# # MoE routed tiles: moving the wait for `y_read` ahead of the row-id copy on the GpSimd queue, with the row-load gate moved there

A Trainium2 kernel in raw Bass, reviewed for correctness before it was run.

## The reference

~~~python
import numpy as np
import jax
import jax.numpy as jnp
def _softmax(x, axis=-1):
    return jax.nn.softmax(x, axis=axis)
def _gelu(x):
    return jax.nn.gelu(x, approximate=True)
def _silu(x):
    return jax.nn.silu(x)
def _sigmoid(x):
    return jax.nn.sigmoid(x)
def _layernorm(x, axis=-1, eps=1e-05):
    m = jnp.mean(x, axis=axis, keepdims=True)
    v = jnp.var(x, axis=axis, keepdims=True)
    return (x - m) / jnp.sqrt(v + eps)
def _scatter_add(tgt, idx, src, axis=0):
    return tgt.at[idx].add(src)
def _segment_sum(src, seg, n):
    return jax.ops.segment_sum(src, seg, n)
kernel_name = 'mk_seq_preln_d1_jaxref_r4_0d9228'
def setup_inputs(seed: int=0):
    np.random.seed(seed)
    _w = jnp.asarray
    def _L0_attn_setup():
        import jax, jax.numpy as jnp
        import numpy as np
        BASE_FREQUENCY = 10000.0
        LRP = 17
        MIN_L = 1.0 - LRP / 100.0
        SDT_L = (BASE_FREQUENCY - MIN_L * BASE_FREQUENCY) * 2.0
        ARM_ATTENTION = 2.0
        HEADS_DIM = 64
        def _nrope(xs, base, angle_range):
            N, T, d = xs.shape
            half = d // 2
            inv_freq = base ** (-jnp.arange(half, dtype=jnp.float32) / half)
            pos = jnp.arange(T, dtype=jnp.float32)
            scale = angle_range / jnp.maximum(T - 1, 1)
            ang = pos[:, None] * inv_freq[None, :] * scale
            cos, sin = (jnp.cos(ang), jnp.sin(ang))
            x1, x2 = (xs[..., :half], xs[..., half:])
            return jnp.concatenate([x1 * cos - x2 * sin, x1 * sin + x2 * cos], axis=-1)
        key = jax.random.key(seed)
        ks = jax.random.split(key, 9)
        B, T, E = (4, 256, 256)
        x = jax.random.normal(ks[0], (B, T, E), dtype=jnp.float32)
        def w(k):
            return jax.random.normal(k, (E, E), dtype=jnp.float32) * 0.02
        z = jnp.zeros((E,), dtype=jnp.float32)
        return {'x': x, 'Wq': w(ks[1]), 'bq': z, 'Wk': w(ks[2]), 'bk': z, 'Wv': w(ks[3]), 'bv': z, 'Wo': w(ks[4]), 'bo': z, 'nrope_freq': jnp.zeros((1,), dtype=jnp.float32)}
    _L0_attn_in = _L0_attn_setup()
    def _L0_ffn_setup():
        import jax, jax.numpy as jnp
        import numpy as np
        B, T, D = (4, 1024, 256)
        E = 8
        TOP_K = 2
        FFN = 768
        HALF = FFN // 2
        def _kaiming_uniform(key, shape, fan_in):
            bound = 1.0 / np.sqrt(fan_in)
            return jax.random.uniform(key, shape, jnp.float32, -bound, bound)
        key = jax.random.key(seed)
        ks = jax.random.split(key, 7)
        x = jax.random.normal(ks[0], (B, T, D), jnp.float32)
        gate_w = _kaiming_uniform(ks[1], (E, D), D) * 0.01
        w_up = _kaiming_uniform(ks[2], (E, FFN, D), D)
        w_down = _kaiming_uniform(ks[3], (E, D, HALF), HALF)
        sg_gate = _kaiming_uniform(ks[4], (HALF, D), D)
        sg_up = _kaiming_uniform(ks[5], (HALF, D), D)
        sg_down = _kaiming_uniform(ks[6], (D, HALF), HALF)
        return {'x': x, 'gate_w': gate_w, 'w_up': w_up, 'w_down': w_down, 'sg_gate': sg_gate, 'sg_up': sg_up, 'sg_down': sg_down}
    _L0_ffn_in = _L0_ffn_setup()
    _d = {'L0_attn_x': _L0_attn_in['x'], 'L0_attn_Wq': _L0_attn_in['Wq'], 'L0_attn_bq': _L0_attn_in['bq'], 'L0_attn_Wk': _L0_attn_in['Wk'], 'L0_attn_bk': _L0_attn_in['bk'], 'L0_attn_Wv': _L0_attn_in['Wv'], 'L0_attn_bv': _L0_attn_in['bv'], 'L0_attn_Wo': _L0_attn_in['Wo'], 'L0_attn_bo': _L0_attn_in['bo'], 'L0_attn_nrope_freq': _L0_attn_in['nrope_freq'], 'L0_ffn_gate_w': _L0_ffn_in['gate_w'], 'L0_ffn_w_up': _L0_ffn_in['w_up'], 'L0_ffn_w_down': _L0_ffn_in['w_down'], 'L0_ffn_sg_gate': _L0_ffn_in['sg_gate'], 'L0_ffn_sg_up': _L0_ffn_in['sg_up'], 'L0_ffn_sg_down': _L0_ffn_in['sg_down']}
    _x0 = _d['L0_attn_x']
    _d['L0_attn_x'] = jax.random.normal(jax.random.fold_in(jax.random.key(seed), 1), (2, 2048, 256), dtype=_x0.dtype)
    del _x0
    return _d
def reference(L0_attn_x, L0_attn_Wq, L0_attn_bq, L0_attn_Wk, L0_attn_bk, L0_attn_Wv, L0_attn_bv, L0_attn_Wo, L0_attn_bo, L0_attn_nrope_freq, L0_ffn_gate_w, L0_ffn_w_up, L0_ffn_w_down, L0_ffn_sg_gate, L0_ffn_sg_up, L0_ffn_sg_down):
    def _L0_attn_ref(x, Wq, bq, Wk, bk, Wv, bv, Wo, bo, nrope_freq):
        import jax, jax.numpy as jnp
        import numpy as np
        BASE_FREQUENCY = 10000.0
        LRP = 17
        MIN_L = 1.0 - LRP / 100.0
        SDT_L = (BASE_FREQUENCY - MIN_L * BASE_FREQUENCY) * 2.0
        ARM_ATTENTION = 2.0
        HEADS_DIM = 64
        def _nrope(xs, base, angle_range):
            N, T, d = xs.shape
            half = d // 2
            inv_freq = base ** (-jnp.arange(half, dtype=jnp.float32) / half)
            pos = jnp.arange(T, dtype=jnp.float32)
            scale = angle_range / jnp.maximum(T - 1, 1)
            ang = pos[:, None] * inv_freq[None, :] * scale
            cos, sin = (jnp.cos(ang), jnp.sin(ang))
            x1, x2 = (xs[..., :half], xs[..., half:])
            return jnp.concatenate([x1 * cos - x2 * sin, x1 * sin + x2 * cos], axis=-1)
        B, T, E = x.shape
        HD = HEADS_DIM
        H = E // HD
        half = HD // 2
        q = (x @ Wq + bq).reshape(B, T, H, HD).transpose(0, 2, 1, 3)
        k = (x @ Wk + bk).reshape(B, T, H, HD).transpose(0, 2, 1, 3)
        v = (x @ Wv + bv).reshape(B, T, H, HD).transpose(0, 2, 1, 3)
        q_content, q_spatial = (q[..., :half], q[..., half:])
        k_content, k_spatial = (k[..., :half], k[..., half:])
        base = jax.nn.sigmoid(nrope_freq[0]) * SDT_L + MIN_L * BASE_FREQUENCY
        rng = ARM_ATTENTION * jnp.pi
        q_spatial = _nrope(q_spatial.reshape(B * H, T, half), base, rng).reshape(B, H, T, half)
        k_spatial = _nrope(k_spatial.reshape(B * H, T, half), base, rng).reshape(B, H, T, half)
        q = jnp.concatenate([q_content, q_spatial], axis=-1)
        k = jnp.concatenate([k_content, k_spatial], axis=-1)
        score = jnp.einsum('bhqd,bhkd->bhqk', q, k) / jnp.sqrt(jnp.float32(HD))
        attn = jax.nn.softmax(score, axis=-1)
        out = jnp.einsum('bhqk,bhkd->bhqd', attn, v)
        out = out.transpose(0, 2, 1, 3).reshape(B, T, E)
        return out @ Wo + bo
    def _L0_ffn_ref(x, gate_w, w_up, w_down, sg_gate, sg_up, sg_down):
        import jax, jax.numpy as jnp
        import numpy as np
        B, T, D = (4, 1024, 256)
        E = 8
        TOP_K = 2
        FFN = 768
        HALF = FFN // 2
        def _kaiming_uniform(key, shape, fan_in):
            bound = 1.0 / np.sqrt(fan_in)
            return jax.random.uniform(key, shape, jnp.float32, -bound, bound)
        b, t, d = x.shape
        xf = x.reshape(b * t, d)
        N = xf.shape[0]
        logits = xf @ gate_w.T
        topk_logits, topk_idx = jax.lax.top_k(logits, TOP_K)
        topk_w = jax.nn.softmax(topk_logits.astype(jnp.float32), axis=-1).astype(x.dtype)
        comb = jnp.zeros((N, E), x.dtype).at[jnp.arange(N)[:, None], topk_idx].add(topk_w)
        wg = w_up[:, :HALF, :]
        wu = w_up[:, HALF:, :]
        out = jnp.zeros_like(xf)
        for e in range(E):
            g = xf @ wg[e].T
            u = xf @ wu[e].T
            y = jax.nn.silu(g) * u @ w_down[e].T
            out = out + comb[:, e:e + 1] * y
        shared = jax.nn.silu(xf @ sg_gate.T) * (xf @ sg_up.T) @ sg_down.T
        return (shared + out).reshape(b, t, d)
    x = L0_attn_x
    x = x + _L0_attn_ref(_layernorm(x, axis=-1), L0_attn_Wq, L0_attn_bq, L0_attn_Wk, L0_attn_bk, L0_attn_Wv, L0_attn_bv, L0_attn_Wo, L0_attn_bo, L0_attn_nrope_freq)
    x = x + _L0_ffn_ref(_layernorm(x, axis=-1), L0_ffn_gate_w, L0_ffn_w_up, L0_ffn_w_down, L0_ffn_sg_gate, L0_ffn_sg_up, L0_ffn_sg_down)
    return x
_drawn_inputs = setup_inputs
def setup_inputs(seed=0):
    import zlib
    import numpy as np
    out = dict(_drawn_inputs(seed))
    spreads = {'L0_attn_bq': (0.0, 0.8),
     'L0_attn_bk': (0.0, 0.8),
     'L0_attn_bv': (0.0, 0.1),
     'L0_attn_bo': (0.0, 0.1)}
    factors = {'L0_attn_Wq': 8.0, 'L0_attn_Wk': 8.0, 'L0_attn_Wv': 8.0}
    for name, (base, spread) in spreads.items():
        noise = np.random.default_rng([zlib.crc32(name.encode()), seed]).standard_normal(out[name].shape)
        drawn = base * np.exp(spread * noise) if base else spread * noise
        out[name] = jnp.asarray(drawn.astype(out[name].dtype))
    for name, factor in factors.items():
        out[name] = (out[name] * factor).astype(out[name].dtype)
    return out
~~~

## The kernel before

This version passed the check below.

Parts that the change does not touch are left out, as marked.

~~~python
import concourse.bass as bass
from concourse import mybir
from contextlib import ExitStack
import numpy as np
def add_ffn_kernel(nc, x, wq, bq, wk, bk, wv, bv, wo, bo, freq, gate_t, experts, out):
    F32, F16, I32, U32 = mybir.dt.float32, mybir.dt.float16, mybir.dt.int32, mybir.dt.uint32
    ALU, ACT, AX = mybir.AluOpType, mybir.ActivationFunctionType, mybir.AxisListType
    ds = bass.ds
    P = 128
    N, D = x.shape
    B, H, HD = 2, 4, 64
    T = N // B
    NT, TB = N // P, T // P
    KD = D // P
    QB = 512
    NQ = T // QB
    NK = T // P
    HP = H // 2
    NBLK = B * NQ * HP
    RH = HD // 4
    EPS = 1e-5
    AHEAD = 1
    ROW = 2 + 2 * D
    GS = 4
    WS = 16.0
    XS_ = 32.0
    NE, FF = 9, 384
    UPW = KD * 2 * FF
    DNW = 3 * D
    EARLY = 6
    CH = 2 * FF
    MT = 256
    SHARED_TILES = N // MT
    S1 = 10
    SLOT_TILES = 2 * N // MT + 7
    SDT = (10000.0 - (1.0 - 17 / 100.0) * 10000.0) * 2.0
    MINB = (1.0 - 17 / 100.0) * 10000.0
    ROT = 2.0 * np.pi / (T - 1)
    ctx = ExitStack()
    with ctx:
        def sb(name, shape, dt):
            return ctx.enter_context(nc.sbuf_tensor(name, shape, dt))
        def sem(name):
            return ctx.enter_context(nc.semaphore(name))
# ... lines 45 to 47 left out
        UPC, DNC = NE * UPW * 2, NE * DNW * 2
# ... lines 49 to 56 left out
        V = wide[:, UP16 + 4 * QK16:].bitcast(F32).rearrange("p (t d) -> p t d", t=TB)
# ... lines 58 to 64 left out
        OT = sb("OT", [P, HP, QB], F32)
# ... lines 66 to 85 left out
        ang = stage[:, 0, 0:TB * RH].rearrange("p (t j) -> p t j", t=TB)
        empty_ids = stage[:, 1, 0:SLOT_TILES * MT // P].bitcast(U32)
        wst = ring[:, 0:KD * 3 * D].rearrange("p (k n) -> p k n", k=KD)
        def slot(base, s, n):
# ... lines 90 to 97 left out
        ktok = [slot(3584, s, 256).bitcast(F16).rearrange("p (h c) -> p h c", h=H) for s in range(2)]
        zt = sb("zt", [P, ROW], F16)
        ids = sb("ids", [P, 2, 2], U32)
        gate = sb("gate", [P, KD, 8], F32)
        tri = sb("tri", [P, P], F16)
        oneh = sb("oneh", [P, P], F16)
        iot = sb("iot", [P, SLOT_TILES + 16 + 8], F32)
        pos = sb("pos", [P, 2, NT], U32)
        wts = sb("wts", [P, 2, NT], F32)
        exid = sb("exid", [P, SLOT_TILES], I32)
        slots = nc.dram_tensor("slots", (SLOT_TILES * MT, ROW), F16, kind="Internal").ap()
        ytok = nc.dram_tensor("ytok", (2 * N + SLOT_TILES * MT, D), F32, kind="Internal").ap()
        qlo = [accp[:, s, 0:128].bitcast(F16).rearrange("p (h c) -> p h c", h=H) for s in range(2)]
        psum = ctx.enter_context(nc.psum_tensor("psum", [P, 8, 512], F32))
# ... lines 112 to 144 left out
        placed = sem("placed"); routed = sem("routed"); w2_in = [sem(f"w2_in{s}") for s in range(4)]; w2h = sem("w2h"); w2l = sem("w2l")
        scat = [sem(f"scat{h}") for h in range(2)]; xr_in = [sem(f"xr_in{s}") for s in range(2)]; xtT = sem("xtT"); xte = sem("xte")
        g_ready = sem("g_ready"); u_ready = sem("u_ready"); silu = sem("silu"); h_ready = sem("h_ready")
        hh_ready = sem("hh_ready"); hl_ready = sem("hl_ready"); y_ready = sem("y_ready"); y_read = sem("y_read")
        y_out = [sem(f"y_out{s}") for s in range(2)]; gat = [sem(f"gat{s}") for s in range(GS)]; ids_set = sem("ids_set"); ids_kept = sem("ids_kept")
        comb1 = sem("comb1"); comb2 = sem("comb2")
        NORM, SPLIT, TURNX, PROJ, SPLITQK, STORE = 5, 4, 3, 2, 1, 0
        def reused(k):
            return not (isinstance(k, int) and k < 2)
        def schedule(e, b, *stages):
            def tick(k):
# ... lines 156 to 169 left out
        def moments(dve, t, c):
# ... lines 171 to 176 left out
            nc.vector.tensor_tensor(dm[:, :], dm[:, :], dm[:, :], ALU.mult).then_inc(mom, 1)
            nc.vector.tensor_scalar(mu, mu, 0.5, None, ALU.mult).then_inc(mom, 1)
            dve.wait_ge(mom, c * 7 + 5)
            nc.vector.scalar_tensor_tensor(out=va, in0=dm[:, :], scalar=D / 4.0, in1=va,
# ... lines 181 to 192 left out
        ROWS = [1, 2, 3, 3, 3, 3, 3, 3, 3, 3, 3, 2, 0, 0, 0, 0]
# ... lines 194 to 196 left out
        def blocks(e, b, prologue, block, last):
            n = b * (NQ * HP)
            prologue(n, b)
            block(n, b, 0, 0, (0, 1), False, None)
            with e.Fori(0, NQ - 1) as q:
                m = b * (2 * NQ - 2) + q * 2
                block(n + q * 2 + 1, b, q, 1, (q + 1, 0), False, m)
                block(n + q * 2 + 2, b, q + 1, 0, (q + 1, 1), True, m + 1)
            block(n + 2 * NQ - 1, b, NQ - 1, 1, None, False, None)
            last(n, b)
        block_ = nc.Block()
        block_.__enter__()
        @block_.sync
        def _(sp):
# ... lines 211 to 219 left out
            for c in range(SLOT_TILES * MT // P // 13):
                sp.dma_start(zrows[c], zt[:, :].unsqueeze(1).broadcast_to([P, 13, ROW])).then_inc(z_out, 16)
            sp.wait_ge(z_out, 16 * 6)
            sp.dma_start(slots[:, 0:2].rearrange("(c p) n -> p c n", p=P),
# ... lines 224 to 235 left out
        def _(pool):
# ... lines 237 to 246 left out
            pool.memset(ones[:, :], 1.0).then_inc(pset, 1)
            pool.memset(mt[:, :, :].rearrange("p a c -> p (a c)").bitcast(U32), 0).then_inc(pset, 1)
            pool.wait_ge(pset, 8)
            pool.memset(K2[HD:P, :, :].rearrange("p a c -> p (a c)").bitcast(U32), 0).then_inc(pset, 1)
            pool.memset(Q2[HD:P, :, :].rearrange("p a c -> p (a c)").bitcast(U32), 0).then_inc(pset, 1)
            pool.wait_ge(pset, 10)
            pool.memset(K2[HD:HD + 1, :, :].rearrange("p a c -> p (a c)"), 1.0).then_inc(pset, 1)
            pool.wait_ge(pset, 11)
            pool.memset(zt[:, :].bitcast(U32), 0).then_inc(pset, 1)
            pool.iota(empty_ids, pattern=[[P, SLOT_TILES * MT // P]], base=2 * N, channel_multiplier=1).then_inc(pset, 1)
            pool.memset(tri[:, :], 1.0).then_inc(pset, 1)
# ... lines 258 to 270 left out
            def rope(b, k, s):
                g = b * TB + k
                X = qk[s].rearrange("p (h c j) -> p h c j", h=2 * H, c=4)[:, :, 2:4, :]
                cb = cos[:, ds(k, 1), :].unsqueeze(2).broadcast_to([P, 2 * H, 2, RH])
                sbb = sin[:, ds(k, 1), :].unsqueeze(2).broadcast_to([P, 2 * H, 2, RH])
                pool.wait_ge(qk_ready, g + 1)
                pool.wait_ge(rope_done, (g) * 2 + AHEAD)
# ... lines 278 to 282 left out
            def prologue(n, b):
                pool.wait_ge(xn_ready, b * TB + TB)
                bo4 = bo_sb[:, :].unsqueeze(1).broadcast_to([P, 4, D])
                for c in range(4):
                    xs = xres[:, ds(b * TB + 4 * c, 4), :]
# ... lines 288 to 300 left out
            with pool.Fori(0, B) as b:
                schedule(pool, b, (PROJ, rope))
                blocks(pool, b, prologue, block, lambda n, b: None)
        @block_.scalar
        def _(act):
# ... lines 306 to 337 left out
            def s3(b, k, s):
# ... lines 339 to 342 left out
                nc.scalar.activation(qtok[s].rearrange("p h (a c) -> p h a c", a=2),
                                     qv.unsqueeze(2).broadcast_to([P, H, 2, HD]), ACT.Copy).then_inc(hi_done, 1)
                nc.scalar.activation(ktok[s][:, :, 0:HD], kv, ACT.Copy).then_inc(hi_done, 1)
            def s3b(b, k, s):
# ... lines 347 to 352 left out
            def block(n, b, q, hp, nxt, add, m):
                for kt in range(NK):
# ... lines 355 to 363 left out
                    nc.scalar.activation(Pr[:, kt % 4, :, :], spair(kt % 2), ACT.Exp, scale=HD ** -0.5).then_inc(exp_done, 1)
                    if kt == 5 and m is not None:
                        act.wait_ge(st_in[1 - hp], b * ((NQ - 1) * 16) + (q + (hp == 1)) * 16)
                        nc.scalar.activation(upc(m, 0), stage[:, 1 - hp, :], ACT.Copy, scale=XS_).then_inc(wh_done, 1)
# ... lines 368 to 374 left out
        def _(dve):
# ... lines 376 to 380 left out
            dve.wait_ge(aset, 1)
            link(nc.vector.tensor_scalar(sm[:, 2:3], sm[:, 1:2], 1.0, None, ALU.add))
            link(nc.vector.reciprocal(sm[:, 3:4], sm[:, 2:3]))
            link(nc.vector.tensor_scalar(sm[:, 4:5], sm[:, 3:4], SDT, MINB, ALU.mult, ALU.add))
            dve.wait_ge(aset, 2)
            dve.wait_ge(pset, 4)
            link(nc.vector.tensor_scalar(jpos[:, 0:RH], jpos[:, 0:RH], sm[:, 5:6], None, ALU.mult))
            dve.wait_ge(aset, 3)
            link(nc.vector.tensor_tensor(ang, jpos[:, RH:RH + TB].unsqueeze(2).broadcast_to([P, TB, RH]),
                                         jpos[:, 0:RH].unsqueeze(1).broadcast_to([P, TB, RH]), ALU.mult))
            PI = 3.1415925
            link(nc.vector.tensor_scalar(sin[:, :, :], ang, -ROT, float(np.pi), ALU.mult, ALU.add))
# ... lines 393 to 447 left out
            def max_col(n):
                dve.wait_ge(max_done, (n + 1) * 32)
                nc.vector.tensor_reduce(m8[:, :], mx[:, :, :], AX.X, ALU.max).then_inc(m8_done, 1)
                dve.wait_ge(m8_done, n + 1)
                nc.vector.tensor_scalar(mt[:, :, HD:HD + 1], m8[:, :].unsqueeze(2), -1.0, None, ALU.mult).then_inc(negm, 1)
            def max_row(n, b, q, hp):
                dve.wait_ge(mT_ready, n + 1)
# ... lines 455 to 471 left out
            def block(n, b, q, hp, nxt, add, m):
                for kt in range(NK):
                    if kt < 4 and (hp or add):
                        reciprocals(n, kt)
                    if kt == 4 and (hp or add):
                        normed(n, 1 - hp)
                    if nxt:
                        for a in rows_of(kt):
                            row_max(n + 1, a)
                    if add and kt == OUT0:
                        dve.wait_ge(bo_added, b * 4 + 4)
                        add_out(b, q - 1, 0)
                    if add and kt == OUT1:
                        add_out(b, q - 1, 1)
                    if hp and 8 <= kt < 12:
                        if kt == 8:
                            dve.wait_ge(x_in[1], 32)
                            dve.wait_ge(wo_added, b * (2 * NQ) + AHEAD)
                        row_sums(dve, b * -TB + (q * 4 + (TB + kt - 8)))
                    if nxt and kt == 11:
                        max_col(n + 1)
                    if nxt and kt == TURN:
                        max_row(n + 1, b, *nxt)
                    if kt == 12 and m is not None:
                        dve.wait_ge(wh_done, m + 1)
                        nc.vector.scalar_tensor_tensor(out=upc(m, 1), in0=stage[:, 1 - hp, :], scalar=XS_, in1=upc(m, 0),
# ... lines 498 to 520 left out
        def _(pe):
# ... lines 522 to 564 left out
            def m_turn(n):
# ... lines 566 to 568 left out
                m.then_inc(mT_ready, 1)
            def scores(n, q, hp, kt, between=None):
                for hh in range(2):
                    if hh and between:
                        between()
                    h = 2 * hp + hh
# ... lines 575 to 600 left out
            def block(n, b, q, hp, nxt, add, m):
                for kt in range(NK):
                    rows = rows_of(kt) if nxt else []
                    def next_row():
                        if rows:
                            a_mm(n + 1, nxt[0], nxt[1], rows.pop(0))
                    if add and kt == OUT0:
                        pe.wait_ge(ot_ready, n + AHEAD)
                        out_proj(b, q - 1, 0)
                    if add and kt == OUT1:
                        pe.wait_ge(wo_added, (b * NQ + q - 1) * 2 + 1 + AHEAD)
                        out_proj(b, q - 1, 1)
                    if nxt and kt == TURN:
                        if add:
                            pe.wait_ge(wo_added, (b * NQ + q) * 2 + AHEAD)
# ... lines 616 to 627 left out
                    if kt == NK - 1:
                        m.then_inc(pv_done, 1)
                    if kt == 0 and (hp or add):
                        sums(n)
                    next_row()
# ... lines 633 to 646 left out
            with pe.Fori(0, B) as b:
                schedule(pe, b, (TURNX, s1), (PROJ, s2), (STORE, s3))
                blocks(pe, b, prologue, block, last)
        block_.__exit__(None, None, None)
        xn2 = [accp[:, s // 2, s % 2 * D:(s % 2 + 1) * D] for s in range(4)]
        xf = [accd[:, s // 2, s % 2 * D:(s % 2 + 1) * D].rearrange("p (k c) -> p k c", k=KD) for s in range(4)]
# ... lines 653 to 659 left out
        v8 = col(0).rearrange("p (t e) -> p t e", e=8)
        i8 = col(1).bitcast(U32).rearrange("p (t e) -> p t e", e=8)
        i8f = col(2, NT * 2).rearrange("p (t k) -> p t k", k=2)
        oh = [col(3 + k).rearrange("p (t e) -> p t e", e=8) for k in range(2)]
# ... lines 664 to 678 left out
        LATE = 2 * (NE - EARLY)
# ... lines 680 to 683 left out
        def source(d):
            return NE * UPW + d * DNW
        def flow(e, stages, early=None, weights=None, middle=None, rest=None):
            def tick(k, j):
                for ahead, stage_ in stages:
                    if not isinstance(k, int) or 0 <= k + ahead < NT:
                        stage_(k + ahead, (j + ahead) % 4)
            for k in range(-4, 0):
# ... lines 692 to 710 left out
        def again(t):
            return not (isinstance(t, int) and t < 4)
        prep = nc.Block()
        prep.__enter__()
# ... lines 715 to 729 left out
        def _(pool):
            def low(t, s):
                pool.wait_ge(hi2, t + 1)
                pool.tensor_tensor(xs[:, ds(t, 1), D:2 * D], xn2[s].unsqueeze(1), xs[:, ds(t, 1), 0:D],
                                   ALU.subtract).then_inc(lo2, 1)
            flow(pool, [(2, low)])
        @prep.scalar
        def _(act):
            act.sem_inc(xf_ready, 4)
            def high(t, s):
                act.wait_ge(xn2_ready, t + 1)
                nc.scalar.activation(xs[:, ds(t, 1), 0:D], xn2[s].unsqueeze(1), ACT.Copy).then_inc(hi2, 1)
            def columns(t, s):
                act.wait_ge(t2_ready, t + 1)
# ... lines 744 to 763 left out
                pe.wait_ge(xn2_ready, t + 1)
                pe.wait_ge(xf_ready, t + 1)
                for c in range(KD):
                    m = nc.tensor.transpose(banks[s][:, c * P:(c + 1) * P], xn2[s][:, c * P:(c + 1) * P], idf[:, :])
                m.then_inc(t2_ready, 1)
            def logits(t, s):
                pe.wait_ge(xf_ready, t + 5)
                for c in range(KD):
                    m = nc.tensor.matmul(banks[4][:, ds(t * 8, 8)], xf[s][:, c, :], gate[:, c, :], start=(c == 0), stop=(c == KD - 1))
                m.then_inc(lg_ready, 1)
            flow(pe, [(3, turn), (1, logits)])
        @prep.vector
        def _(dve):
            def norm(t, s):
                if again(t):
                    dve.wait_ge(t2_ready, t - 3)
                    dve.wait_ge(lo2, t - 3)
                nc.vector.tensor_scalar(xn2[s], xres[:, ds(t, 1), :].rearrange("p a d -> p (a d)"),
                                        mean[:, ds(t, 1)], rstd[:, ds(t, 1)], ALU.subtract, ALU.mult).then_inc(xn2_ready, 1)
            def split(dst_low, dst_high, src, c):
                dve.wait_ge(w2h, c)
                nc.vector.scalar_tensor_tensor(out=dst_low, in0=src, scalar=XS_, in1=dst_high,
                                               op0=ALU.mult, op1=ALU.subtract).then_inc(w2l, 1)
            def weights(i, j):
                if j < 2:
                    split(late(i * 2 + j, 1), late(i * 2 + j, 0), st_w[j], i * 4 + (j + 1))
                else:
                    d = i * 2 + (j - 2)
                    split(dnc(d, 1), dnc(d, 0), st_w[j].rearrange("p (k d) -> p k d", k=3), i * 4 + (j + 1))
            def middle():
                moments(dve, TB, 3)
                moments_end(dve, TB, 3)
            def rest():
                for j in range(NE - LATE):
                    split(dnc(LATE + j, 1), dnc(LATE + j, 0), st_w[j].rearrange("p (k d) -> p k d", k=3), 2 * LATE + j + 1)
                dve.wait_ge(lg_ready, NT + 4)
                nc.vector.tensor_copy(lg, banks[4][:, 0:NT * 8].rearrange("p (t e) -> p t e", e=8)).then_inc(lg_kept, 1)
            flow(dve, [(4, norm)], early=lambda t: row_sums(dve, t + TB), weights=weights, middle=middle, rest=rest)
        prep.__exit__(None, None, None)
        def part(base, s, n):
            return ring[:, base + s * n:base + (s + 1) * n]
        XT = [part(0, s, 512).bitcast(F16).rearrange("p (a c t) -> p a c t", a=2, c=KD) for s in range(2)]
        SG = [part(1024, s, MT) for s in range(2)]
        HF = [part(1536, s, MT) for s in range(2)]
        HH = [part(2048, s, 384).bitcast(F16).rearrange("p (f t) -> p f t", f=3) for s in range(2)]
        HL = [part(2816, s, 384).bitcast(F16).rearrange("p (f t) -> p f t", f=3) for s in range(2)]
        xr = [stage[:, :, :].rearrange("p a n -> p (a n)").bitcast(F16)[:, s * 2 * ROW:(s + 1) * 2 * ROW]
              .rearrange("p (u n) -> p u n", u=2) for s in range(2)]
        ys = [accd[:, s, :].rearrange("p (u d) -> p u d", u=2) for s in range(2)]
        gbuf = [wide[:, UPC + DNC + s * 8 * D:UPC + DNC + (s + 1) * 8 * D].bitcast(F32)
                .rearrange("p (t k d) -> p t k d", t=2, k=2) for s in range(GS)]
        ST, RT = SHARED_TILES, SLOT_TILES
        def tiles(e, load, up, down, evac, t0, c0, n, also=None):
            def at(i, j):
                return t0 + i, (c0 + j) % 2, c0 + i
            def step(i, j, more=True, before=True):
                up(*at(i, j), (lambda: load(*at(i + 1, j + 1))) if more else None,
                   (lambda: (down(*at(i - 1, j - 1)), evac(*at(i - 1, j - 1)))) if before else None)
            load(*at(0, 0))
            step(0, 0, before=False)
            step(1, 1)
            if also:
                also(1)
            pairs = 0 if also else (n - 3) // 2
            if pairs:
                with e.Fori(0, pairs) as i:
                    for j in range(2):
                        step(i * 2 + (j + 2), j)
            for k in range(2 * pairs + 2, n):
                step(k, k, more=k < n - 1)
                if also:
                    also(k)
            down(*at(n - 1, n - 1)), evac(*at(n - 1, n - 1))
        def fs(s, f):
            return (s + f) % 2
        nothing = lambda *a: None
        moe = nc.Block()
        moe.__enter__()
        @moe.sync
        def _(sp):
            for h in range(2):
                sp.wait_ge(scat[h], 16 * 2 * (NT // 2))
            for j in range(2):
                sp.dma_start(xr[j], slots[j * MT:(j + 1) * MT, :].rearrange("(u p) n -> p u n", p=P)).then_inc(xr_in[j], 16)
            def rows_in(i, j):
                sp.wait_ge(xtT, i * 2 + (S1 + j + 1))
                sp.wait_ge(ids_kept, i * 2 + (j + 1))
                sp.dma_start(xr[j], slots[ds((i * 2 + j + 2) * MT, MT), :].rearrange("(u p) n -> p u n", p=P)).then_inc(xr_in[j], 16)
            with sp.Fori(0, RT // 2 - 1) as i:
                rows_in(i, 0), rows_in(i, 1)
            rows_in(RT // 2 - 1, 0)
            sp.wait_ge(xtT, S1 + RT)
            for s in range(2):
                sp.wait_ge(y_out[s], 32 * ((RT + 1 - s) // 2))
            for c in range(ST + GS):
                if c >= GS:
                    g = c - GS
                    sp.wait_ge(comb2, 2 * g + 2)
                    sp.dma_start(out[g * MT:(g + 1) * MT, :].rearrange("(t p) d -> p t d", p=P),
                                 xres[:, 2 * g:2 * g + 2, :]).then_inc(done, 16)
                if c < ST:
                    sp.dma_start(gbuf[c % GS], ytok[c * 2 * MT:(c + 1) * 2 * MT, :]
                                 .rearrange("(t p k) d -> p t k d", p=P, k=2)).then_inc(gat[c % GS], 16)
            sp.wait_ge(done, 16 * ST)
        @moe.gpsimd
        def _(pool):
            pool.wait_ge(e_out, 16)
            ids_of = wide[:, UPC + DNC:UPC + DNC + NT * ROW].bitcast(U32).rearrange("p (t n) -> p t n", t=NT)[:, :, 0]
            TH = NT // 2
            for k in range(2):
                for h in range(2):
                    if k:
                        pool.wait_ge(scat[h], 16 * TH)
                    pool.iota(ids_of[:, h * TH:(h + 1) * TH], pattern=[[2 * P, TH]], base=h * TH * 2 * P + k,
                              channel_multiplier=2).then_inc(ids_set, 1)
                    pool.wait_ge(ids_set, 2 * k + h + 1)
                    if k == 0 and h == 0:
                        pool.wait_ge(placed, 1)
                    for t in range(h * TH, (h + 1) * TH):
                        pool.indirect_dma_start(out=slots, out_offset=bass.IndirectOffsetOnAxis(ap=pos[:, k, t:t + 1], axis=0),
                                                in_=xrow[:, t, :], in_offset=None).then_inc(scat[h], 16)
            def keep_ids(t, s, i):
                pool.wait_ge(xr_in[s], i * 16 + 16)
                if not (isinstance(i, int) and i == 0):
                    pool.wait_ge(y_out[s], i * 32)
                pool.tensor_copy(ids[:, s, :].unsqueeze(2), xr[s][:, :, 0:2].bitcast(U32)).then_inc(ids_kept, 1)
            def products_out(t, s):
                pool.wait_ge(y_read, t + (S1 + 1))
                pool.wait_ge(ids_kept, t + 1)
                for u in range(2):
                    pool.indirect_dma_start(out=ytok, out_offset=bass.IndirectOffsetOnAxis(ap=ids[:, s, u:u + 1], axis=0),
                                            in_=ys[s][:, u, :], in_offset=None).then_inc(y_out[s], 16)
            keep_ids(0, 0, 0)
            keep_ids(1, 1, 0)
            with pool.Fori(0, RT // 2 - 1) as i:
                for j in range(2):
                    products_out(i * 2 + j, j)
                    keep_ids(i * 2 + (j + 2), j, i + 1)
            products_out(RT - 3, 0)
            keep_ids(RT - 1, 0, RT // 2)
            products_out(RT - 2, 1)
            products_out(RT - 1, 0)
        @moe.scalar
        def _(act):
            def make(shared):
                def load(t, s, c):
                    act.wait_ge(xtT, c + 1)
                    nc.scalar.activation(XT[s], half(4 + s).rearrange("p (a c t) -> p a c t", a=2, c=KD), ACT.Copy).then_inc(xte, 1)
                def up(t, s, c, mid, late_):
                    for f in range(3):
                        act.wait_ge(g_ready, c * 3 + f + 1)
                        nc.scalar.activation(SG[fs(s, f)], banks[fs(s, f)][:, 0:MT], ACT.Silu, scale=1.0 / XS_).then_inc(silu, 1)
                        act.wait_ge(h_ready, c * 3 + f + 1)
                        nc.scalar.activation(HH[s][:, f, :], HF[fs(s, f)], ACT.Copy).then_inc(hh_ready, 1)
                        if f == 0 and mid:
                            mid()
                        if f == 1 and late_:
                            late_()
                def evac(t, s, c):
                    if shared:
                        return
                    act.wait_ge(y_ready, c + 1)
                    act.wait_ge(ids_kept, t + 1)
                    nc.scalar.activation(ys[s], banks[6 + s].rearrange("p (u d) -> p u d", u=2), ACT.Copy).then_inc(y_read, 1)
                return load, up, nothing, evac
            act.wait_ge(rch, 1)
            nc.scalar.activation(edif, dif, ACT.Exp).then_inc(ew, 1)
            tiles(act, *make(True), 0, 0, S1)
            tiles(act, *make(False), 0, S1, RT)
            tiles(act, *make(True), S1, S1 + RT, ST - S1)
        @moe.vector
        def _(dve):
            chain = [0]
            def link(ins):
                chain[0] += 1
                ins.then_inc(rch, 1)
                dve.wait_ge(rch, chain[0])
            dve.wait_ge(lg_kept, 1)
            for t in range(NT):
                nc.vector.max(v8[:, t, :], lg[:, t, :]).then_inc(top_v, 1)
            dve.wait_ge(top_v, NT)
            for t in range(NT):
                nc.vector.max_index(i8[:, t, :], v8[:, t, :], lg[:, t, :]).then_inc(top_i, 1)
            link(nc.vector.tensor_tensor(dif, v8[:, :, 1], v8[:, :, 0], ALU.subtract))
            dve.wait_ge(top_i, NT)
            link(nc.vector.tensor_copy(i8f, i8[:, :, 0:2]))
            for k in range(2):
                link(nc.vector.tensor_tensor(oh[k], iot[:, 0:8].unsqueeze(1).broadcast_to([P, NT, 8]),
                                             i8f[:, :, k:k + 1].broadcast_to([P, NT, 8]), ALU.is_equal))
            nc.vector.tensor_tensor(m16.rearrange("p (t e) -> p t e", e=8), oh[0], oh[1], ALU.add).then_inc(cnt_in, 1)
            link(nc.vector.memset(one, 1.0))
            dve.wait_ge(cnt, 1)
            link(nc.vector.tensor_copy(tot, banks[7][:, 0:NT * 8].rearrange("p (t e) -> p e t", e=8)))
            for e in range(8):
                link(nc.vector.tensor_tensor_scan(inc[:, e, :], one, tot[:, e, :], 0.0, ALU.mult, ALU.add))
            link(nc.vector.tensor_tensor(cmp, inc[:, :, NT - 1:NT].broadcast_to([P, 8, 16]),
                                         iot[:, SLOT_TILES:SLOT_TILES + 16].unsqueeze(1).broadcast_to([P, 8, 16]), ALU.is_gt))
            link(nc.vector.tensor_reduce(nt, cmp, AX.X, ALU.add))
            link(nc.vector.tensor_tensor_scan(endt, one[:, 0:8], nt, 0.0, ALU.mult, ALU.add))
            link(nc.vector.tensor_tensor(start, endt, nt, ALU.subtract))
            link(nc.vector.tensor_scalar(start, start, float(MT), None, ALU.mult))
            link(nc.vector.tensor_tensor(inc, inc, tot, ALU.subtract))
            link(nc.vector.tensor_tensor(inc, inc, start.unsqueeze(2).broadcast_to([P, 8, NT]), ALU.add))
            link(nc.vector.tensor_tensor(off, banks[6][:, 0:NT * 8].rearrange("p (t e) -> p t e", e=8),
                                         inc.rearrange("p e t -> p t e"), ALU.add))
            for k in range(2):
                link(nc.vector.tensor_tensor(prod[k], oh[k], off, ALU.mult))
                link(nc.vector.tensor_reduce(posf[:, k, :], prod[k], AX.X, ALU.add))
            link(nc.vector.tensor_copy(pos[:, :, :], posf))
            dve.sem_inc(placed, 1)
            link(nc.vector.tensor_tensor(tcmp, iot[:, 0:SLOT_TILES].unsqueeze(2).broadcast_to([P, SLOT_TILES, 7]),
                                         endt[:, 0:7].unsqueeze(1).broadcast_to([P, SLOT_TILES, 7]), ALU.is_ge))
            link(nc.vector.tensor_reduce(exf, tcmp, AX.X, ALU.add))
            link(nc.vector.tensor_copy(exid[:, :], exf))
            dve.wait_ge(ew, 1)
            link(nc.vector.tensor_scalar(dif, edif, 1.0, None, ALU.add))
            link(nc.vector.reciprocal(dif, dif))
            link(nc.vector.tensor_scalar(wts[:, 0, :], dif, XS_ ** -2, None, ALU.mult))
            link(nc.vector.tensor_tensor(wts[:, 1, :], edif, wts[:, 0, :], ALU.mult))
            dve.sem_inc(routed, 1)
            def make(shared):
                def up(t, s, c, mid, late_):
                    for f in range(3):
                        dve.wait_ge(silu, c * 3 + f + 1)
                        dve.wait_ge(u_ready, c * 3 + f + 1)
                        nc.vector.tensor_tensor(HF[fs(s, f)], banks[2 + fs(s, f)][:, 0:MT], SG[fs(s, f)], ALU.mult).then_inc(h_ready, 1)
                        dve.wait_ge(hh_ready, c * 3 + f + 1)
                        nc.vector.tensor_tensor(HL[s][:, f, :], HF[fs(s, f)], HH[s][:, f, :], ALU.subtract).then_inc(hl_ready, 1)
                        if f == 1 and late_:
                            late_()
                def evac(t, s, c):
                    if not shared:
                        return
                    dve.wait_ge(y_ready, c + 1)
                    x2 = xres[:, ds(t * 2, 2), :].rearrange("p u d -> p (u d)")
                    nc.vector.scalar_tensor_tensor(out=x2, in0=banks[6 + s], scalar=XS_ ** -2, in1=x2,
                                                   op0=ALU.mult, op1=ALU.add).then_inc(y_read, 1)
                return nothing, up, nothing, evac
            def combine(g):
                dve.wait_ge(y_read, S1 + RT if g < S1 else g + RT + 1)
                dve.wait_ge(gat[g % GS], 16 * (g // GS + 1))
                for k in range(2):
# ... lines 1006 to 1012 left out
            def beside(k):
                for g in with_tile.get(k, ()):
                    combine(g)
            tiles(dve, *make(True), 0, 0, S1)
            tiles(dve, *make(False), 0, S1, RT)
            tiles(dve, *make(True), S1, S1 + RT, ST - S1, beside)
            for g in range(11, ST):
                combine(g)
        @moe.tensor
        def _(pe):
            def make(shared):
                def expert(t):
                    return NE - 1 if shared else pe.value_load(exid[0:1, ds(t, 1)], min_val=0, max_val=NE - 2)
                def load(t, s, c):
                    if not shared:
                        pe.wait_ge(xr_in[s], t * 8 + (16 - 8 * s))
                    if not (isinstance(c, int) and c < 2):
                        pe.wait_ge(xte, c - 1)
                    for a in range(2):
                        for ch in range(KD):
                            for u in range(2):
                                src = xs[:, ds(t * 2 + u, 1), :].rearrange("p a n -> p (a n)") if shared else xr[s][:, u, 2:ROW]
                                o = a * D + ch * P
                                j = (a * KD + ch) * 2 + u
                                m = nc.tensor.transpose(half(4 + s)[:, j * P:(j + 1) * P], src[:, o:o + P], idh[:, :])
                    m.then_inc(xtT, 1)
                def up(t, s, c, mid, late_):
                    pe.wait_ge(xte, c + 1)
                    e = expert(t)
                    for f in range(3):
                        for gu, sm_ in ((0, g_ready), (1, u_ready)):
                            b_ = banks[2 * gu + fs(s, f)][:, 0:MT]
                            if not (isinstance(c, int) and c * 3 + f < 2):
                                pe.wait_ge((silu, h_ready)[gu], c * 3 + (f - 1))
                            j = 0
# ... lines 1048 to 1053 left out
                            m.then_inc(sm_, 1)
                        if f == 0 and mid:
                            mid()
                        if f == 1 and late_:
                            late_()
                def down(t, s, c):
                    e = expert(t)
                    pe.wait_ge(hl_ready, c * 3 + 3)
                    if not (isinstance(c, int) and c < 2):
                        pe.wait_ge(y_read, c - 1)
                    for u in range(2):
                        j = 0
# ... lines 1066 to 1075 left out
            nc.tensor.matmul(banks[7][:, 0:NT * 8], oneh[:, :], m16, start=True, stop=True).then_inc(cnt, 1)
            tiles(pe, *make(True), 0, 0, S1)
            pe.wait_ge(routed, 1)
            tiles(pe, *make(False), 0, S1, RT)
            tiles(pe, *make(True), S1, S1 + RT, ST - S1)
        moe.__exit__(None, None, None)
_INS = ["x", "wq", "bq", "wk", "bk", "wv", "bv", "wo", "bo", "freq", "gate_t", "experts"]
def kernel(L0_attn_x, L0_attn_Wq, L0_attn_bq, L0_attn_Wk, L0_attn_bk, L0_attn_Wv, L0_attn_bv, L0_attn_Wo, L0_attn_bo,
# ... lines 1084 to 1089 left out
    D, P = x.shape[-1], 128
    sg = _np.concatenate([_np.asarray(L0_ffn_sg_gate), _np.asarray(L0_ffn_sg_up)], 0)[None]
    up = _np.concatenate([_np.asarray(L0_ffn_w_up), sg], 0)
    up = up.transpose(0, 2, 1).reshape(up.shape[0], D // P, P, -1).transpose(2, 0, 1, 3).reshape(P, -1)
    down = _np.concatenate([_np.asarray(L0_ffn_w_down), _np.asarray(L0_ffn_sg_down)[None]], 0)
    down = down.transpose(0, 2, 1).reshape(down.shape[0], -1, P, D).transpose(2, 0, 1, 3).reshape(P, -1)
    given = dict(x=x.reshape(-1, D), wq=L0_attn_Wq, bq=L0_attn_bq, wk=L0_attn_Wk, bk=L0_attn_bk, wv=L0_attn_Wv,
# ... lines 1097 to 1100 left out
    for name in _INS:
        a = _np.ascontiguousarray(given[name])
        arrays[f"in_{name}"] = a
        args.append(nc.dram_tensor(f"in_{name}", a.shape, _mybir.dt.from_np(a.dtype), kind="ExternalInput").ap())
    args.append(nc.dram_tensor("out_rows", (x.size // D, D), _mybir.dt.float32, kind="ExternalOutput").ap())
# ... lines 1106 to 1109 left out
~~~

## The change

The GpSimd queue saves each routed tile's row ids out of `xr` so that the row buffer can be refilled, then scatters the finished products to `ytok` by those ids. The change puts the wait for tile t's `y_read` ahead of the copy that saves tile t+1's ids; that copy still stands just before tile t's scatter is issued. The wait for the transposes moves from the sync queue into `keep_ids`, so one semaphore, `ids_kept`, releases `xr`. The copy itself becomes an integer add with zeros taken from `zt`.

~~~diff
--- before.py
+++ after.py
@@ -845,9 +845,8 @@
                 sp.wait_ge(scat[h], 16 * 2 * (NT // 2))
             for j in range(2):
                 sp.dma_start(xr[j], slots[j * MT:(j + 1) * MT, :].rearrange("(u p) n -> p u n", p=P)).then_inc(xr_in[j], 16)
             def rows_in(i, j):
-                sp.wait_ge(xtT, i * 2 + (S1 + j + 1))
                 sp.wait_ge(ids_kept, i * 2 + (j + 1))
                 sp.dma_start(xr[j], slots[ds((i * 2 + j + 2) * MT, MT), :].rearrange("(u p) n -> p u n", p=P)).then_inc(xr_in[j], 16)
             with sp.Fori(0, RT // 2 - 1) as i:
                 rows_in(i, 0), rows_in(i, 1)
@@ -881,29 +880,33 @@
                         pool.wait_ge(placed, 1)
                     for t in range(h * TH, (h + 1) * TH):
                         pool.indirect_dma_start(out=slots, out_offset=bass.IndirectOffsetOnAxis(ap=pos[:, k, t:t + 1], axis=0),
                                                 in_=xrow[:, t, :], in_offset=None).then_inc(scat[h], 16)
-            def keep_ids(t, s, i):
-                pool.wait_ge(xr_in[s], i * 16 + 16)
-                if not (isinstance(i, int) and i == 0):
-                    pool.wait_ge(y_out[s], i * 32)
-                pool.tensor_copy(ids[:, s, :].unsqueeze(2), xr[s][:, :, 0:2].bitcast(U32)).then_inc(ids_kept, 1)
-            def products_out(t, s):
-                pool.wait_ge(y_read, t + (S1 + 1))
-                pool.wait_ge(ids_kept, t + 1)
+            def keep_ids(t, s, loads, stores):
+                pool.wait_ge(xtT, t + (S1 + 1))
+                pool.wait_ge(xr_in[s], loads)
+                if stores is not None:
+                    pool.wait_ge(y_out[s], stores)
+                pool.tensor_tensor(ids[:, s, :].unsqueeze(2), xr[s][:, :, 0:2].bitcast(U32),
+                                   zt[:, 0:4].bitcast(U32).unsqueeze(2), ALU.add).then_inc(ids_kept, 1)
+            def products_out(s):
                 for u in range(2):
                     pool.indirect_dma_start(out=ytok, out_offset=bass.IndirectOffsetOnAxis(ap=ids[:, s, u:u + 1], axis=0),
                                             in_=ys[s][:, u, :], in_offset=None).then_inc(y_out[s], 16)
-            keep_ids(0, 0, 0)
-            keep_ids(1, 1, 0)
+            def tile_out(t, s, loads, stores):
+                pool.wait_ge(y_read, t + (S1 + 1))
+                pool.wait_ge(ids_kept, t + 1)
+                keep_ids(t + 1, 1 - s, loads, stores)
+                products_out(s)
+            keep_ids(0, 0, 16, None)
+            tile_out(0, 0, 16, None)
             with pool.Fori(0, RT // 2 - 1) as i:
                 for j in range(2):
-                    products_out(i * 2 + j, j)
-                    keep_ids(i * 2 + (j + 2), j, i + 1)
-            products_out(RT - 3, 0)
-            keep_ids(RT - 1, 0, RT // 2)
-            products_out(RT - 2, 1)
-            products_out(RT - 1, 0)
+                    tile_out(i * 2 + (j + 1), 1 - j, i * 16 + 32, i * 32 + 32)
+            tile_out(RT - 2, 1, 16 * (RT // 2 + 1), 32 * (RT // 2))
+            pool.wait_ge(y_read, S1 + RT)
+            pool.wait_ge(ids_kept, RT)
+            products_out(0)
         @moe.scalar
         def _(act):
             def make(shared):
                 def load(t, s, c):
~~~

## The check

The check is the build for the chip, then a run in the instruction-level simulator with its race detector on. The run must end, and the outputs must be finite and agree with the reference within bounds. The ways it can end:

A. it passes
B. a data race: two accesses to the same memory (SBUF, PSUM or DRAM) that nothing orders, a PSUM bank conflict among them
C. a semaphore race: a wait that different increments can meet, or an increment or clear that is not ordered with a wait and can change what the wait sees
D. deadlock or hang: instructions wait on each other for ever, whether the build finds the cycle, the simulator stops, or the run times out
E. NaN or inf turns up in an output or on the way
F. wrong values: finite, but they differ from the reference by more than the check allows
G. a read of memory that was never written or still holds another tile's data, or an access out of bounds
H. the build refuses the kernel: no space, an operand or instruction that the hardware rules do not allow, or a check of the builder such as low-precision accumulation
I. the chip stops the program with an error

## The review, before the run

Constants: N = 4096 and MT = 256, so RT = 32 + 7 = 39, S1 = 10, and the GpSimd loop runs RT // 2 - 1 = 18 trips.

**`xr` refill (most at risk, since a wait was deleted).** The sync queue now waits only for `ids_kept >= 2i+j+1` before overwriting `xr[j]`. That count is reached when `keep_ids(2i+j)` completes. `keep_ids` first runs `pool.wait_ge(xtT, t + (S1 + 1))`, and `xtT` rises on the last transpose of that tile. Transposes, id read and refill are therefore chained PE → GpSimd → sync. The kernel already used this kind of chain: `evac` relies on `ids_kept` to cover `y_out`. Safe.

**Load counts.** Tile t needs 16·(t//2+1) on `xr_in[t%2]`.
- Tiles 0 and 1 use 16.
- In the loop, t = 2i+1+j with s = 1-j. The next tile is 2i+2 in slot 0 or 2i+3 in slot 1. Both are load number i+2, so 16i+32 is right.
- The tail saves tile 38 with 16·20 = 320, which is right.

A further load into a slot is issued only after `keep_ids` saw the previous one in full, so no two loads share a semaphore in flight.

**Store counts.** `ids[:, s]` is rewritten only after the scatter that read it.
- For tile 2i+2, slot 0 has scattered tiles 0..2i, which is i+1 tiles of 32.
- For tile 2i+3, slot 1 has scattered 1..2i+1, also i+1.
- The argument 32i+32 matches both.
- The tail waits for 32·19 = 608, covering tiles 0..36.
- The sync queue's final waits are 640 and 608, matching 20 and 19 scatters.

**Coverage.** The tiles scattered are 0, 1..36, 37 and 38, in slots matching their parity. Ids are saved for 0, 1, 2..37 and 38. `ids_kept` reaches 39, as the last wait asks.

**Deadlock.** In step k the PE runs `load(k+1)` before `down(k-1)`.
- `load(k+1)` needs the row load released by `keep_ids(k-1)`.
- The new order makes `keep_ids(k-1)` need `y_read` for tile k-2, `xtT` for k-1 and the scatter of k-3.
- Tile k-2 goes through `down` and `evac` in step k-1, and tile k-1 is transposed in step k-2.
- Every edge points to an earlier step.

At the start, `keep_ids(0)` needs only `xtT = 11`, which releases tile 2 for step 1. `evac(0)` then lets `keep_ids(1)` release tile 3 for step 2. Had the order needed `y_read` of tile k-1, it would lock; it does not.

**`ys`.** `evac(t)` waits for `ids_kept >= t+1`, and `keep_ids(t)` waited for the scatter of t-2 in that slot. The scatter waits for `y_read >= t+S1+1`. Safe.

**Scatter of current ids.** `tile_out` waits for `ids_kept >= t+1` before issuing. The interposed `keep_ids(t+1)` writes the other slot. Only the last two tiles' scatters can overlap, as before.

**Semaphore races.** `ids_kept` rises only on GpSimd and `xtT` only on PE. The `y_read` thresholds are unchanged, including 49 for the last tile.

**The add with zeros.** All three operands are uint32 views of shape [P, 2, 1], aligned to 4 bytes and starting at partition 0. The Trainium skill's GPSIMD Engine Reference says an add with both inputs and the output in one 32-bit integer dtype is exact. Ids stay below 8192 + 9984 = 18176, so an fp32 path would be exact too. `zt` is fully cleared in the first block by `pool.memset(zt[:, :].bitcast(U32), 0)`.

The place that deserves the least trust is `zt` as a source of zeros this late. It is a tensor of its own and no shown line writes it again, but some lines are left out. A nonzero word there would misplace rows.

Chances: A 90%, B 3%, C 1%, D 2%, E 0.5%, F 1.5%, G 0.5%, H 1.3%, I 0.2%.

Forecast: A.

## The result

The version passed the check.

## An earlier try

An earlier version of this change was refused by the build:

~~~text
AssertionError: tensor_tensor on nc.gpsimd: max on dt.uint32 tiles is rejected by neuron-cc (NCC_EBIR039 "Integer operation max with dtype uint32 not supported on Pool engine"): the neuron-cc build used here keeps 32-bit integer compares, max and min on the Vector engine by policy (the compiler back end's canOpExecuteOnPool), not for want of a Pool datapath; use nc.vector.tensor_tensor, and revisit this check if neuron-cc changes that policy
  line 1109, in kernel: add_ffn_kernel(nc, *args)
  line 867, in add_ffn_kernel: @moe.gpsimd
  line 900, in _: keep_ids(0, 0, 16, None)
  line 889, in keep_ids: pool.tensor_tensor(ids[:, s, :].unsqueeze(2), xr[s][:, :, 0:2].bitcast(U32), xr[s][:, :, 0:2].bitcast(U32),
~~~

From that version to this one:

~~~diff
--- before.py
+++ after.py
@@ -880,20 +880,20 @@
                         pool.wait_ge(placed, 1)
                     for t in range(h * TH, (h + 1) * TH):
                         pool.indirect_dma_start(out=slots, out_offset=bass.IndirectOffsetOnAxis(ap=pos[:, k, t:t + 1], axis=0),
                                                 in_=xrow[:, t, :], in_offset=None).then_inc(scat[h], 16)
             def keep_ids(t, s, loads, stores):
                 pool.wait_ge(xtT, t + (S1 + 1))
                 pool.wait_ge(xr_in[s], loads)
                 if stores is not None:
                     pool.wait_ge(y_out[s], stores)
-                pool.tensor_tensor(ids[:, s, :].unsqueeze(2), xr[s][:, :, 0:2].bitcast(U32), xr[s][:, :, 0:2].bitcast(U32),
-                                   ALU.max).then_inc(ids_kept, 1)
+                pool.tensor_tensor(ids[:, s, :].unsqueeze(2), xr[s][:, :, 0:2].bitcast(U32),
+                                   zt[:, 0:4].bitcast(U32).unsqueeze(2), ALU.add).then_inc(ids_kept, 1)
             def products_out(s):
                 for u in range(2):
                     pool.indirect_dma_start(out=ytok, out_offset=bass.IndirectOffsetOnAxis(ap=ids[:, s, u:u + 1], axis=0),
                                             in_=ys[s][:, u, :], in_offset=None).then_inc(y_out[s], 16)
             def tile_out(t, s, loads, stores):
                 pool.wait_ge(y_read, t + (S1 + 1))
                 pool.wait_ge(ids_kept, t + 1)
                 keep_ids(t + 1, 1 - s, loads, stores)
                 products_out(s)
~~~

## Which parts matter

Each of these was run through the same check:

- the change without its part at lines 849 to 849 (from `sp.wait_ge(xtT, i * 2 + (S1 + j + 1))`) of the kernel before: passed the check

## Why

**The deleted wait on the sync queue.** `rows_in` now refills `xr[j]` after only `sp.wait_ge(ids_kept, i * 2 + (j + 1))`. That count is reached when `keep_ids` for tile 2i+j completes. `keep_ids` opens with `pool.wait_ge(xtT, t + (S1 + 1))`, which for t = 2i+j is the value the deleted line waited for, i*2 + (S1 + j + 1). The transposes and the id read therefore both precede the refill.

The run with the deleted line kept also passed, so that line does not decide the result. Deleting it without the new wait in `keep_ids` would leave nothing shown that orders PE's reads of tile 0 before the load of tile 2. For a later tile t, `tile_out` has already waited for `y_read` of tile t-1, and PE's `load` of t stands before its `down` of t-1 (not run; the line that raises `y_ready` is left out).

**The tighter waits on GpSimd.** Previously the ids of tile k-1 were saved after the scatter of tile k-3. They are now saved inside `tile_out` for tile k-2, after `pool.wait_ge(y_read, t + (S1 + 1))` with t = k-2. The queue's order of copies and scatters is the same in both versions (ids 0, ids 1, scatter 0, ids 2, scatter 1, and so on); what moved ahead of the copy is the wait for `y_read`. This spends one step of slack.

In PE's code for step k, `load` of tile k+1 (the `mid` call) stands before `down` of tile k-1 (the `late_` call). `down` of tile k-2 stands in step k-1, ahead of both. The load waits for rows released by `keep_ids(k-1)`, which needs `y_read` only up to tile k-2, the transposes of tile k-1 (step k-2) and the scatter of tile k-3, so every edge points backwards.

One more would lock. Take a `keep_ids(t)` placed behind a wait for `y_read` of its own tile. On ScalarE, `evac` has `act.wait_ge(ids_kept, t + 1)` before the activation that raises `y_read`. GpSimd would wait for `y_read` and ScalarE for `ids_kept`, each held by the other (not run).

**Reuse of `ids` and `ys`.** In the loop, tile 2i+2 (slot 0) and tile 2i+3 (slot 1) both wait for `y_out` to reach 32i+32. That is i+1 tiles of two 16-count scatters, the last being the tile two earlier. `evac` inherits this order through `ids_kept`. An argument of `i * 32` would let `ids` be rewritten while the earlier scatter may still be reading it (not run).

The tail waits 32·19 = 608 for the even tiles 0 to 36. `ids_kept` counts 1 + 1 + 36 + 1 = 39 = RT, which meets `pool.wait_ge(ids_kept, RT)`.

**The operation.** The earlier try used `ALU.max` with the uint32 view of `xr` as both inputs and the build refused it: "Integer operation max with dtype uint32 not supported on Pool engine". The message gives compares, max and min as the operations kept on the Vector engine. `ALU.add` with zeros from `zt` was accepted.

Ids stay below 8192 + 9984 = 18176, so the sum is exact even through fp32. `zt` is cleared by `pool.memset(zt[:, :].bitcast(U32), 0)`, and no shown line writes it again. A nonzero word in `zt[:, 0:4]` would change the row ids that the scatter uses.

**Not settled.** No run shows whether the plain `tensor_copy` would pass in the new order, or what the moved waits do to the time. The copy keeps its place in the queue and has more to wait for, so the code gives no reason to expect an earlier refill. The left-out lines could touch `zt`; only the passing outputs speak against that.

## On a chip

The pass says nothing of speed on a chip, and no chip run is shown. The Trainium skill's GPSIMD Engine Reference warns that consecutive Pool instructions do not order the Q7 cores against each other; the code answers this with `pool.wait_ge(ids_kept, t + 1)` before the scatter that reads `ids`. The same page gives the 32-bit integer add as exact there, so the page raises no doubt about the add's result; the rest of the chip's behaviour is not shown here.

## The review in hindsight

The forecast was right. The deciding step was the deadlock trace: it named what `keep_ids(k-1)` now needs, "`y_read` for tile k-2", set that against PE's order of `load` and `down`, and said that needing tile k-1 would lock. The chain PE → GpSimd → sync for the deleted wait was also right, and this version, which passes without that wait on the sync queue, agrees.

One real gap is in the add. The review closed alignment, shape and exactness and named its doubt about the zeros, but did not ask whether the build accepts a 32-bit integer operation of that kind on GpSimd. The earlier try, alike but for `ALU.max` and its second operand, was refused at exactly that place. The page the review cited for exactness also says the compiler back end rejects the add on 64-bit tiles; that clause bears on the build question and was left unused. The small chance on H was right but not argued.

## What to carry to other kernels

When a wait is deleted because another semaphore is meant to cover it, find the instruction that raises that semaphore and check that it waits for the same count the deleted line did. When work moves behind another wait in its queue, write down which tile's result it now needs and compare that with the other engines' program order, since one step more can close a cycle. For an integer operation on GpSimd, check the exact operation and dtype against the build's rules: here uint32 add was accepted and uint32 max was refused.
